# A change to a kernel

A Trainium2 kernel in Tile. Each change is traced through the code before it is run; then its result is given, and at the end why.

## The inputs

From the reference program:

~~~python
kernel_name = 'mk_seq_preln_d4_jaxref_r8_f404c4'
~~~

The reference program's inputs, by name, type and shape:

~~~text
L0_attn_x: float32 [8, 512, 128]
L0_attn_Wq: float32 [128, 128]
L0_attn_gq: float32 [128]
L0_attn_bq: float32 [128]
L0_attn_Wk: float32 [128, 128]
L0_attn_gk: float32 [128]
L0_attn_bk: float32 [128]
L0_attn_Wv: float32 [128, 128]
L0_attn_gv: float32 [128]
L0_attn_bv: float32 [128]
L0_attn_Wp: float32 [128, 128]
L0_attn_bp: float32 [128]
L0_ffn_Wm: float32 [128, 128]
L0_ffn_bm: float32 [128]
L0_ffn_expert_emb: float32 [16, 16]
L0_ffn_W1: float32 [16, 16, 64]
L0_ffn_b1: float32 [16, 64]
L0_ffn_W2: float32 [16, 64, 16]
L0_ffn_b2: float32 [16, 16]
L0_ffn_Wo: float32 [128, 128]
L0_ffn_bo: float32 [128]
L1_attn_w_qkv: float32 [384, 128]
L1_attn_w_out: float32 [128, 128]
L1_ffn_index_b: int32 [256]
L1_ffn_index_t: int32 [256]
L1_ffn_sw1: float32 [64, 128]
L1_ffn_sb1: float32 [64]
L1_ffn_sw2: float32 [64, 128]
L1_ffn_sb2: float32 [64]
L1_ffn_sw3: float32 [128, 64]
L1_ffn_sb3: float32 [128]
L1_ffn_s_ln_g: float32 [64]
L1_ffn_s_ln_b: float32 [64]
L1_ffn_sg_w: float32 [1, 128]
L1_ffn_sg_b: float32 [1]
L1_ffn_eg_w: float32 [8, 128]
L1_ffn_eg_b: float32 [8]
L1_ffn_exp_bias: float32 [8]
L1_ffn_ew1: float32 [8, 64, 128]
L1_ffn_eb1: float32 [8, 64]
L1_ffn_ew2: float32 [8, 64, 128]
L1_ffn_eb2: float32 [8, 64]
L1_ffn_ew3: float32 [8, 128, 64]
L1_ffn_eb3: float32 [8, 128]
L1_ffn_sel_ln_g: float32 [64]
L1_ffn_sel_ln_b: float32 [64]
L2_attn_q_w: float32 [16, 64, 128]
L2_attn_q_b: float32 [16, 1, 64]
L2_attn_k_w: float32 [16, 64, 128]
L2_attn_k_b: float32 [16, 1, 64]
L2_attn_v_w: float32 [16, 64, 128]
L2_attn_v_b: float32 [16, 1, 64]
L2_attn_l_w: float32 [128, 1024]
L2_attn_l_b: float32 [1, 128]
L2_ffn_expert_weights: float32 [1024, 2]
L2_ffn_expert_indices: int32 [1024, 2]
L2_ffn_w1_A: float32 [512, 128]
L2_ffn_w1_B: float32 [512, 512]
L2_ffn_w2_A: float32 [512, 512]
L2_ffn_w2_B: float32 [512, 128]
L3_attn_W1: float32 [128, 128]
L3_attn_W2: float32 [128, 128]
L3_attn_bias: float32 [128]
L3_attn_embeddings_table: float32 [21, 128]
L3_ffn_w_gate: float32 [352, 128]
L3_ffn_w_up: float32 [352, 128]
L3_ffn_w_down: float32 [128, 352]
~~~

## The kernel

This version passes the check below. Parts that the changes do not touch are left out, as marked.

~~~python
from types import SimpleNamespace
from contextlib import ExitStack, contextmanager
import numpy as np
import concourse.bacc as bacc
import concourse.bass as bass
import concourse.tile as tile
from concourse import mybir
from concourse.bass_utils import run_bass_kernel_spmd
F32 = mybir.dt.float32
I32 = mybir.dt.int32
U32 = mybir.dt.uint32
AF = mybir.ActivationFunctionType
ALU = mybir.AluOpType
AX = mybir.AxisListType
P = 128
D = 128
NB = 8
TB = 512
J = TB // P
NT = NB * J
EPS = 1e-5
def _constants():
    p = np.arange(P)
    ident = np.eye(P)
    mask8 = p[:, None] // 8 == p[None, :] // 8
    mask16 = p[:, None] // 16 == p[None, :] // 16
    parts = {
        "ident": ident,
        "mask8": mask8,
        "mask16": mask16,
        "half16": (p[:, None] // 16) % 2 == np.arange(2)[None, :],
        "half64": p[:, None] // 64 == np.arange(2)[None, :],
# ... lines 33 to 41 left out
def _layout(w):
    parts = _constants()
    late = ("ident", "iota8", "iota512")
    blobs = {"c": {k: parts.pop(k) for k in late}, "ce": parts}
    blobs["a0"] = {
        "wq": w["L0_attn_Wq"].T,
        "wk": w["L0_attn_Wk"].T,
        "wv": w["L0_attn_Wv"].T,
        "wp": w["L0_attn_Wp"].T,
# ... lines 51 to 53 left out
    blobs["f0"] = {
# ... lines 55 to 60 left out
        "b2": np.tile(w["L0_ffn_b2"].T, (8, 1)),
# ... lines 62 to 77 left out
    blobs["a2"] = {
# ... lines 79 to 81 left out
        "qb": w["L2_attn_q_b"].reshape(8, P).T,
        "kb": w["L2_attn_k_b"].reshape(8, P).T,
# ... lines 84 to 97 left out
    blobs["l3w"] = {
# ... lines 99 to 101 left out
        "down": w["L3_ffn_w_down"],
# ... lines 103 to 108 left out
    blobs["bc"] = {
# ... lines 110 to 113 left out
        "vb": w["L2_attn_v_b"].reshape(1, 1024),
        "lb": w["L2_attn_l_b"].reshape(1, D),
        "bp": w["L0_attn_bp"][None, :],
        "bo": w["L0_ffn_bo"][None, :],
# ... lines 118 to 120 left out
def _joined(blobs):
    arrays, spans = {}, {}
    for blob, parts in blobs.items():
        at, spans[blob] = 0, {}
# ... lines 125 to 127 left out
        arrays[blob] = np.ascontiguousarray(np.concatenate(list(parts.values()), 1))
    return arrays, spans
def body(ctx, tc, dram, spans, x_in, ib, it, ic, ei, out):
    nc = tc.nc
    const = ctx.enter_context(tc.tile_pool(name="const", bufs=1))
    resid = ctx.enter_context(tc.tile_pool(name="resid", bufs=1))
    stat = ctx.enter_context(tc.tile_pool(name="stat", bufs=3))
    norm = ctx.enter_context(tc.tile_pool(name="norm", bufs=2))
    banks = {}
    @contextmanager
    def psum(tags):
        with tc.tile_pool(
            name="psum", bufs=1, space=bass.MemoryType.PSUM, reuse_waits="tile"
# ... lines 141 to 143 left out
    def bank2():
        return banks["pool"].tile([P, 2, TB], F32, tag="two", name="ps2", bufs=banks["tags"]["two"])
    def bank3():
        return banks["pool"].tile([P, 3, TB], F32, tag="three", name="ps3", bufs=banks["tags"]["three"])
    def bank(tag="one"):
        if tag == "one" and "own" in banks:
            return banks["own"]
        return banks["pool"].tile([P, TB], F32, tag=tag, name="ps1", bufs=banks["tags"][tag])
    early = ExitStack()
    first = early.enter_context(tc.tile_pool(name="first", bufs=1))
    def load(blob, engine, pool=const):
        rows, cols = dram[blob].shape
# ... lines 156 to 158 left out
    x = [resid.tile([P, J, D], F32, tag=f"x{b}", name=f"x{b}") for b in range(NB)]
    c = load("c", nc.scalar)
    c.update(load("ce", nc.scalar, first))
    for b in range(NB):
        nc.sync.dma_start(x[b], x_in[b * TB : (b + 1) * TB, :].rearrange("(j p) d -> p j d", p=P))
    a0 = load("a0", nc.scalar, first)
    rows = load("rows", nc.scalar, first)
    n_bc = dram["bc"].shape[1]
    bc_t = const.tile([P, n_bc], F32, tag="blob_bc", name="blob_bc")
    nc.sync.dma_start(bc_t, dram["bc"].partition_broadcast(P))
    bc = {k: bc_t[:, lo:hi] for k, (lo, hi) in spans["bc"].items()}
    f0 = load("f0", nc.scalar, first)
    l1 = load("l1", nc.sync, first)
    idx_bc = first.tile([P, 2, 256], I32, tag="idx_bc", name="idx_bc")
    idx_col = first.tile([P, 2, 2], I32, tag="idx_col", name="idx_col")
    for k, src in enumerate((ib, it)):
        nc.sync.dma_start(idx_bc[:, k, :], src.partition_broadcast(P))
# ... lines 176 to 179 left out
    f2, a2 = {}, {}
# ... lines 181 to 183 left out
    half = const.tile([P, 64], F32, tag="half", name="half")
    nc.vector.memset(half, -0.5)
    turn = [0]
    def evacuate(dst, src):
        turn[0] ^= 1
        if turn[0]:
            nc.scalar.copy(dst, src)
        else:
            nc.vector.tensor_copy(dst, src)
    def rstd_(t, var):
        nc.gpsimd.tensor_scalar(t, var, EPS, None, ALU.add)
        nc.gpsimd.tensor_tensor(t, t, half[:, : t.shape[-1]], ALU.pow)
    def mm(out_, lhs, rhs, start=True, stop=True):
        nc.tensor.matmul(out_, lhs, rhs, start=start, stop=stop)
    def by_token(terms, bias, width=D, tiles=J, by=None):
        ps = bank()
        pv = ps[:, : tiles * width].rearrange("p (j n) -> p j n", j=tiles)
        n = len(terms)
        for j in range(tiles):
            for i, (lhs, rhs) in enumerate(terms):
                last = bias is None and j == tiles - 1 and i == n - 1
                mm(pv[:, j, :], lhs(j), rhs, start=(j == 0 and i == 0), stop=last)
        if bias is not None:
            n = bias.shape[0]
            mm(
                pv,
                ones if by is None else by,
                bias.unsqueeze(1).to_broadcast([n, tiles, width]),
# ... lines 212 to 215 left out
    def add_to_residual(b, pv):
        nc.vector.tensor_tensor(x[b], x[b], pv, ALU.add)
    def cols(t, j):
        return t[:, j * P : (j + 1) * P]
    def layer0():
        with ExitStack() as st:
            once = st.enter_context(tc.tile_pool(name="f0c", bufs=1))
# ... lines 223 to 230 left out
            G = J * 8
            wide = [P, G, 16]
# ... lines 233 to 265 left out
            def stats(b):
                l0[b]["by"] = stats_of(x[b], J)
            def scale(b):
# ... lines 269 to 283 left out
            def project(b):
                for k, name in enumerate(("wv", "wq", "wk")):
                    ps = bank()
                    mm(ps, a0[name], l0[b]["xt"])
                    nc.scalar.copy(hs[k][:, b, :], ps)
                    nc.vector.bn_stats(bst[k][:, b, :], ps)
# ... lines 290 to 346 left out
            def choice(b):
                d, ex = by_expert(depth, b), by_expert(acc, b)
                place, top, sm = small("place"), small("top"), small("sm")
                eq, one, left = big("eq"), big("one"), big("left")
# ... lines 351 to 389 left out
            with (
                tc.tile_pool(name="a0h", bufs=1) as hp,
                tc.tile_pool(name="a0", bufs=2) as ap,
# ... lines 393 to 438 left out
            wp = st.enter_context(tc.tile_pool(name="f0", bufs=2))
            def spread(b, k):
                gs = wp.tile([P, 4, TB], F32, tag="gs", name="gs", bufs=3)
                src = gates[b].rearrange("(h k e) t -> k h e t", h=8, k=4)[k]
# ... lines 443 to 448 left out
            def first_half(b, e):
# ... lines 450 to 458 left out
                bias = f0["b1"][:, e : e + 1]
# ... lines 460 to 462 left out
            def second_half(b, e, hm, gs):
                po = bank()
# ... lines 465 to 525 left out
            with tc.manual_schedule():
# ... lines 527 to 550 left out
                def first(n):
# ... lines 552 to 600 left out
    def scaled(dst, src, by, n, j0=0):
        nb, rs = by
        for j in range(j0, n):
            nc.scalar.activation(
# ... lines 605 to 607 left out
                bias=nb[:, j : j + 1],
                scale=rs[:, j : j + 1],
            )
    t = [{} for _ in range(NB)]
    def stats(b):
        t[b]["by"] = stats_of(x[b], J)
    def scale(b, part=(0, J)):
# ... lines 615 to 617 left out
    def turned(pool, tag, src, bufs=2):
        ps = bank()
# ... lines 620 to 651 left out
        ps = bank()
# ... lines 653 to 657 left out
    def put_rows(b, pool, engine, tag=None):
        put = pool.tile([P, 4 if tag else 2, TB], F32, tag=tag or "put", name="put")
# ... lines 660 to 665 left out
        ps = bank()
# ... lines 667 to 676 left out
    def layer1():
        with tc.tile_pool(name="l1", bufs=2) as wp, tc.tile_pool(name="l1c", bufs=1) as once:
# ... lines 679 to 689 left out
            def project_q(b):
                pq = bank()
# ... lines 692 to 696 left out
            def project_kv(b):
                pk = bank2()
# ... lines 699 to 722 left out
            def attend(b):
                po = bank2()
# ... lines 725 to 732 left out
                pv = po[:, :, :288].rearrange("p a (j n) -> p a j n", j=2)
# ... lines 734 to 750 left out
            def output(b):
                ot = t[b]["ot"]
                add_to_residual(b, by_token([(lambda j: cols(ot, j), l1["wout"])], None))
# ... lines 754 to 764 left out
            def gated(z, pv, n):
                s = wp.tile([P, J, 64], F32, tag="s", name="s")
                nc.scalar.activation(s[:, :n, :], pv[:, :, :64], AF.Tanh, scale=0.5)
                def rest_of_it():
                    nc.vector.scalar_tensor_tensor(
                        s[:, :n, :], s[:, :n, :], 1.0, pv[:, :, :64], ALU.add, ALU.mult
                    )
                    nc.vector.scalar_tensor_tensor(
                        z, s[:, :n, :], 0.5, pv[:, :, 64:], ALU.mult, ALU.mult
                    )
                return rest_of_it
            def f_product(b):
                fxt = t[b]["fxt"]
                pv = by_token([(lambda j: cols(fxt, j), l1["sw12"])], bc["sb12"], by=top_row)
# ... lines 779 to 796 left out
            def z_turned(zn, i, n, by_vector=False):
# ... lines 798 to 806 left out
                nc.scalar.activation(
# ... lines 808 to 810 left out
                    bias=l1["slb"][:64],
                    scale=l1["slg"][:64],
# ... lines 813 to 815 left out
            def z_out(b):
                zt = zts[b % 2]
                pv = by_token([(lambda j: cols(zt, j), l1["sw3"][:65])], None)
                scaled_add(b, pv, rest)
            def z_out_by_three(b):
                zt = zts[b % 2]
                pv = by_token([(lambda j: cols(zt, j), l1["sw3"][:65])], None)
# ... lines 823 to 837 left out
                    c_["row", m] = row = once.tile([P, D], F32, tag=f"row{m}", name="row")
# ... lines 839 to 841 left out
            def chosen_products():
# ... lines 843 to 845 left out
                    nc.tensor.transpose(cols(ps, m), c_["row", m], ident)
# ... lines 847 to 859 left out
                for m in range(2):
                    two = c_["two"][m]
# ... lines 862 to 869 left out
            def chosen_gates():
                sc = c_["sc"]
                wide = [P, 2, 8]
                biased = once.tile(wide, F32, tag="biased", name="biased")
                c_["one"] = one = once.tile(wide, F32, tag="one", name="one")
# ... lines 875 to 878 left out
                bias = bc["exp_bias"].unsqueeze(1).to_broadcast(wide)
# ... lines 880 to 882 left out
                    at = wp.tile([P, 8], U32, tag="at", name="at")
# ... lines 884 to 896 left out
            def chosen_select():
                for m in range(2):
                    two, s = c_["two"][m], c_["s", m]
# ... lines 900 to 902 left out
                    one = c_["one"][:, m, :].unsqueeze(2).to_broadcast([P, 8, 64])
# ... lines 904 to 957 left out
            def chosen_shared_out():
                pv = by_token([(lambda j: cols(zts[2], j), l1["sw3"][:65])], None, tiles=2)
# ... lines 960 to 963 left out
            def chosen_products_out():
                pts = c_["pts"]
                c_["po"] = po = bank()
                for m in range(2):
                    pom = po[:, m * D : (m + 1) * D]
                    for i in range(4):
                        mm(
# ... lines 971 to 976 left out
                    mm(
# ... lines 978 to 983 left out
            def chosen_out():
                po = c_["po"][:, : 2 * D].rearrange("p (m d) -> p m d", m=2)
                nc.vector.tensor_tensor(val, val, po, ALU.add)
# ... lines 987 to 991 left out
            def chosen_put_product():
                c_["pv"] = put_product(c_["put"])
            def chosen_put():
                scaled_add(0, c_["pv"], inv)
            stages = (
                (f_stats, -3),
                (turn_, 0),
                (lambda b: scale(b, (0, 3 if b > 2 else J)), 1),
# ... lines 1000 to 1002 left out
                (stats, 2),
# ... lines 1004 to 1008 left out
                (output, -2),
                (k_map, 0),
                (lambda b: b > 2 and scale(b, (3, J)), 1),
# ... lines 1012 to 1017 left out
            with tc.manual_schedule():
                nc.scalar.activation(
                    stat.tile([P, J], F32, tag="nb", name="nb")[:, :1], half[:, :1], AF.Exp
# ... lines 1021 to 1032 left out
                for b in range(1, NB):
# ... lines 1034 to 1036 left out
                for i in range(NB):
                    for f, lag in stages:
                        if 0 <= i + lag < NB and (f, i) != (turn_, 0):
# ... lines 1040 to 1042 left out
                output(6)
# ... lines 1044 to 1050 left out
                output(7)
# ... lines 1052 to 1057 left out
                c_["put"] = put_rows(0, wp, nc.vector)
# ... lines 1059 to 1082 left out
                t[5]["gated"]()
# ... lines 1084 to 1088 left out
                t[6]["gated"]()
# ... lines 1090 to 1093 left out
                t[7]["gated"]()
# ... lines 1095 to 1117 left out
                nc.gpsimd.tensor_tensor(
                    x[0], x[0], bc["lb"].unsqueeze(1).to_broadcast([P, J, D]), ALU.add
# ... lines 1120 to 1123 left out
    def fp4_scale(pool, src, blocks, bufs=1, room=None):
        shape = [P, blocks, 16]
        room = room or blocks
        s3 = src.rearrange("p (n k) -> p n k", k=16)
        sc = pool.tile([P, room], F32, tag=f"fsc{room}", name="fsc", bufs=bufs)[:, :blocks]
        rc = pool.tile([P, room], F32, tag=f"frc{room}", name="frc", bufs=bufs)[:, :blocks]
        a = pool.tile([P, room, 16], F32, tag=f"fa{room}", name="fa", bufs=bufs)[:, :blocks, :]
# ... lines 1131 to 1135 left out
        nc.vector.tensor_tensor(a, s3, rc.unsqueeze(2).to_broadcast(shape), ALU.mult)
        return sc, a
    def fp4_round(pool, dst, sc, a, blocks, room=None):
# ... lines 1139 to 1141 left out
        nc.vector.tensor_scalar(
            m.bitcast(I32), a.bitcast(I32), 0x7F800000, None, ALU.bitwise_and
        )
        nc.vector.tensor_scalar(m, m, 1.0, 1.5 * 2.0**22, ALU.max, ALU.mult)
        nc.vector.tensor_tensor(a, a, m, ALU.add)
        nc.vector.tensor_tensor(a, a, m, ALU.subtract)
        nc.gpsimd.tensor_tensor(
            dst.rearrange("p (n k) -> p n k", k=16),
            a,
            sc.unsqueeze(2).to_broadcast(shape),
            ALU.mult,
        )
    wt = {}
    gates2 = tc.dram_tile([8, 2, TB], F32, name="gates2")
    def late():
# ... lines 1157 to 1163 stand in the diff
            def hook(frame, kind):
                for f in steps.pop((frame, kind), ()):
                    f()
            def norm_steps(b, dst, bias=None, part=(0, J)):
                t = {}
                tiles = range(*part)
                js = slice(*part)
                def stats():
                    s6 = stat.tile([P, J, 6], F32, tag="s6", name="s6")
                    t["mv"] = mv = stat.tile([P, J, 2], F32, tag="mv", name="mv")
                    t["rs"] = rs = stat.tile([P, J], F32, tag="rs", name="rs")
                    for j in tiles:
                        nc.vector.bn_stats(s6[:, j, :], x[b][:, j, :])
                    for j in tiles:
                        nc.vector.bn_aggr(mv[:, j, :], s6[:, j, :])
# ... lines 1179 to 1182 left out
                def scale():
                    rs, nb = t["rs"], t["nb"]
                    t["xn"] = xn = norm.tile([P, J, D], F32, tag="xn", name="xn")
                    for j in tiles:
                        nc.scalar.activation(
                            xn[:, j, :],
                            x[b][:, j, :],
                            AF.Identity,
                            bias=nb[:, j : j + 1],
                            scale=rs[:, j : j + 1],
                        )
                    if bias is not None:
                        nc.gpsimd.tensor_tensor(
                            x[b][:, js, :],
                            x[b][:, js, :],
                            bc[bias].unsqueeze(1).to_broadcast([P, len(tiles), D]),
                            ALU.add,
                        )
                def turn_():
                    ps = bank()
# ... lines 1203 to 1205 left out
                return stats, scale, turn_, t
            def new_xt(b):
                def make():
                    xts[b] = wp.tile([P, TB], F32, tag="xt", name="xt")
                    return xts[b]
                return make
            def values(n):
                if n < N:
                    b, cc = divmod(n, 8)
                    ps = bank("c")
                    pv = ps.rearrange("p (j n) -> p j n", j=J)
                    for j in range(J):
                        mm(
                            pv[:, j, :],
                            cols(xts[b], j),
                            cols(a2["v"], cc),
# ... lines 1222 to 1242 stand in the diff
                    sm = wp.tile([P, J, 2], F32, tag="sm", name="sm")
                    vs = wp.tile([P, J, 2, 64], F32, tag="vs", name="vs")
                    exs[n] = ex, sm, vs
                ex, sm, vs = exs[n]
                tiles = (2 * half, 2 * half + 1)
                made = {}
                for kt in tiles:
                    ps = bank2()
                    for i in range(2):
                        r = slice(64 * i, 64 * (i + 1))
                        for m in range(2):
                            at_ = kt * P + 64 * m
                            mm(ps[64 * m : 64 * (m + 1), i, :], k[r, at_ : at_ + 64], q[r, :])
                    nm = wp.tile([P, 2], F32, tag="nm", name="nm", bufs=4)
                    nc.vector.tensor_reduce(nm, ps, AX.X, ALU.max, negate=True)
                    made[kt] = ps, nm
                for kt in tiles:
                    ps, nm = made[kt]
                    ex[kt] = wp.tile([P, 2, TB], F32, tag="ex", name="ex", bufs=7)
                    for i in range(2):
                        nc.scalar.activation(
                            ex[kt][:, i, :],
                            ps[:, i, :],
                            AF.Exp,
                            bias=nm[:, i : i + 1],
                            accum_out=sm[:, kt, i : i + 1],
                        )
                    if kt == tiles[0]:
                        between()
            def weigh(n, half):
                ex, sm, vs = exs[n]
                tiles = slice(2 * half, 2 * half + 2)
                nc.vector.reciprocal(sm[:, tiles, :], sm[:, tiles, :])
                nc.gpsimd.tensor_tensor(
                    vs[:, tiles, :, :],
                    vs_[n][:, tiles, :].rearrange("p j (i n) -> p j i n", i=2),
                    sm[:, tiles, :].unsqueeze(3).to_broadcast([P, 2, 2, 64]),
                    ALU.mult,
                )
            def context(n):
                ex, sm, vs = exs.pop(n)
                ps = bank("c")
                for kt in range(J):
                    for i in range(2):
                        mm(
# ... lines 1288 to 1293 left out
                ct = wp.tile([P, TB], F32, tag="ct", name="ct")
                nc.scalar.copy(ct, ps)
                return ct
            def output(n, ct):
                b, cc = divmod(n, 8)
                if cc == 0:
                    outs[b] = bank("o")
                for j in range(J):
                    mm(
                        cols(outs[b], j),
                        cols(ct, j),
                        cols(a2["l"], cc),
                        start=(cc == 0 and j == 0),
                        stop=(cc == 7 and j == J - 1),
                    )
                if cc == 7 and n < N - 1:
                    add_to_residual(b, outs[b].rearrange("p (j d) -> p j d", j=J))
# ... lines 1311 to 1313 left out
            def fetch(b):
                ges[b] = lp.tile([P, 4, TB], F32, tag="ge", name="ge")
                for i in range(2):
                    nc.sync.dma_start(
                        ges[b][64 * i : 64 * (i + 1), :, :],
                        gates2.rearrange("(c i) b t -> i b c t", i=2)[i, b]
                        .unsqueeze(0)
                        .to_broadcast([64, 4, TB]),
                    )
            def experts(b, xt, meanwhile):
                cg = lp.tile([P, 4, TB], F32, tag="cg", name="cg")
                hms, pcs = {}, {}
                def low(cc):
                    pa = bank()
                    mm(pa, cols(f2["w1a"], cc), xt)
                    a = lp.tile([P, TB], F32, tag="lowa", name="lowa", bufs=2)
                    nc.vector.tensor_copy(a, pa)
                    return a
                def up(cc, a, fs):
                    for f in fs:
                        hms[cc, f] = wp.tile([P, 2, TB], F32, tag="ex", name="hm", bufs=7)
                        p1 = bank2()
                        for i in range(2):
                            r = slice(64 * i, 64 * (i + 1))
                            mm(p1[:, i, :], w1b[r, cc, f * P : (f + 1) * P], a[r, :])
                        nc.scalar.activation(hms[cc, f], p1, AF.Gelu)
                def down(cc, fs):
                    if fs[0] == 0:
                        pcs[cc] = bank("c")
                    for f in fs:
                        for i in range(2):
                            e = 2 * cc + i
                            mm(
                                pcs[cc][64 * i : 64 * (i + 1), :],
                                w2a[:, f, e * 64 : (e + 1) * 64],
                                hms[cc, f][:, i, :],
# ... lines 1350 to 1352 left out
                    if fs[-1] == 3:
                        nc.vector.tensor_tensor(cg[:, cc, :], pcs[cc], ges[b][:, cc, :], ALU.mult)
                a = low(0)
                for cc in range(5):
                    nxt = low(cc + 1) if cc < 3 else None
                    for fs in ((0, 1), (2, 3)):
                        if cc < 4:
                            up(cc, a, fs)
                        if cc == 0 and fs[0] == 0:
                            meanwhile()
                        if cc > 0:
                            down(cc - 1, fs)
# ... lines 1365 to 1367 left out
                def last():
                    ps = bank("c")
                    for j in range(J):
                        for i in range(4):
                            mm(
# ... lines 1373 to 1378 left out
                    add_to_residual(b, ps.rearrange("p (j d) -> p j d", j=J))
                return last
# ... lines 1381 to 1383 left out
            def tap_weights():
                w = lp.tile([P, 4, TB], F32, tag="cg", name="tapw")
                more = lp.tile([P, TB], F32, tag="tapx", name="tapx")
                for k, i in enumerate(turned_taps):
                    part = w[:, k // 4, :] if k < 16 else more
                    tap_w[i] = cols(part, k % 4)
                    yield lambda i=i: nc.scalar.activation(
                        tap_w[i], l3["w2"], AF.Copy, scale=l3["taps"][:, i : i + 1]
                    )
            def shared3(b):
                t = {}
                def xp():
                    if "xp" not in t:
                        t["xp"] = lp.tile([P, pad + TB], F32, tag="xp", name="xp", bufs=2)
# ... lines 1398 to 1404 left out
            def layer3(b, xp, tile_, part=(0, J), conv_bank="one", h_tag="h"):
# ... lines 1406 to 1411 left out
                def block(tag, bufs=1):
                    return lambda: lp.tile([P, TB], F32, tag=tag, name=tag, bufs=bufs)
                def tap(i):
                    return xp()[:, pad - i + lo : pad - i + hi], l3["taps"][:, i : i + 1]
                def conv_v(*taps):
                    acc = tile_("acc", block("acc", 2))[:, lo:hi]
                    for i in taps:
                        src, w = tap(i)
                        if "acc" in t:
                            nc.vector.scalar_tensor_tensor(acc, src, w, acc, ALU.mult, ALU.add)
                        else:
                            nc.vector.tensor_scalar(acc, src, w, None, ALU.mult)
                        t["acc"] = acc
                def conv_s(*taps):
                    for i in taps:
                        src, w = tap(i)
                        if "acs" not in t:
                            t["acs"] = p = tile_("acs", block("acs", 2))[:, lo:hi]
                            nc.scalar.activation(p, src, AF.Copy, scale=w)
                        else:
                            p = block("prod", 3)()[:, :n]
                            nc.scalar.activation(p, src, AF.Copy, scale=w)
                            nc.gpsimd.tensor_tensor(t["acs"], t["acs"], p, ALU.add)
                def conv_p():
                    t["conv"] = ps = bank(conv_bank)
                    for j in range(j0, j1):
                        mm(
# ... lines 1439 to 1444 left out
                def conv_tile(j):
                    if j == j0:
                        t["conv"] = bank(conv_bank)
                    for i in (0, *turned_taps):
                        mm(
# ... lines 1450 to 1466 left out
                def conv_out():
                    if "conv" not in t:
                        conv_p()
                    for j in range(j0, j1):
                        mm(
# ... lines 1472 to 1478 left out
                def quant_x1():
                    src = t2["xn"][:, j0:j1, :].rearrange("p j d -> p (j d)")
                    t["fx"] = fp4_scale(lp, src, n // 16, 1 if whole else 2)
                def quant_x2():
                    t["xq"] = t["fx"][1].rearrange("p n k -> p (n k)")
                    fp4_round(lp, t["xq"], *t["fx"], n // 16)
                def turn_x():
                    ps = bank()
                    for j in range(j1 - j0):
                        nc.tensor.transpose(cols(ps, j), cols(t["xq"], j), ident)
                    t["xt"] = xt = tile_("xt", block("xt3", 2))[:, lo:hi]
                    nc.scalar.copy(xt, ps[:, :n])
                def h_tile():
                    if h_tag == "h":
                        return lp.tile([P, J, I3], F32, tag="h", name="h")
                    wide = lp.tile([P, 4, TB], F32, tag=h_tag, name="h")
                    flat = wide.rearrange("p a t -> p (a t)")
                    return flat[:, : J * I3].rearrange("p (j i) -> p j i", j=J)
                def gated(j, at_end=False, thirds=True):
                    h = tile_("h", h_tile)
                    if not at_end:
                        pg, pu = bank(), bank()
                    else:
                        two = bank2()
                        pg, pu = two[:, 0, :], two[:, 1, :]
                    mm(pg[:, :I3], cols(t["xt"], j - j0), wt["gate"])
                    mm(pu[:, :I3], cols(t["xt"], j - j0), wt["up"])
                    s = lp.tile([P, I3], F32, tag="s", name="s", bufs=2)
                    nc.scalar.activation(s, pg[:, :I3], AF.Tanh, scale=0.5)
                    if at_end and thirds:
                        u = block("prod", 3)()[:, :I3]
                        nc.scalar.activation(u, pu[:, :I3], AF.Copy, scale=0.5)
                    def rest():
                        nc.vector.scalar_tensor_tensor(s, s, 1.0, pg[:, :I3], ALU.add, ALU.mult)
                        if at_end and thirds:
                            nc.gpsimd.tensor_tensor(h[:, j, :], s, u, ALU.mult)
                        else:
                            nc.vector.scalar_tensor_tensor(
                                h[:, j, :], s, 0.5, pu[:, :I3], ALU.mult, ALU.mult
                            )
                    t["rest", j] = rest
                def gated_v(j):
                    t.pop(("rest", j))()
# ... lines 1522 to 1524 left out
                def quant_h1(i):
                    t["fh", i] = fp4_scale(lp, pair(i), 44)
                def quant_h2(i):
                    fp4_round(lp, pair(i), *t["fh", i], 44)
                def quant_h2_tile(i, j):
                    sc, a = t["fh", i]
                    k = slice(22 * j, 22 * (j + 1))
                    h = tile_("h", h_tile)
                    fp4_round(lp, h[:, 2 * i + j, :], sc[:, k], a[:, k, :], 22)
                def turn_h(i):
                    h = tile_("h", h_tile)
                    ht = tile_("ht", lambda: lp.tile([P, J, 3, P], F32, tag="ht", name="ht"))
                    for j in (2 * i, 2 * i + 1):
                        pt = bank()
                        for k, w in chunks:
                            nc.tensor.transpose(
                                pt[:w, k * P : (k + 1) * P], h[:, j, k * P : k * P + w], ident
                            )
                        nc.scalar.copy(
                            ht[:, j, :2, :], pt[:, : 2 * P].rearrange("p (i n) -> p i n", i=2)
                        )
                        nc.scalar.copy(ht[:96, j, 2, :], pt[:96, 2 * P : 3 * P])
                def down():
                    ht = tile_("ht", None)
                    po = bank()
                    for j in range(j0, j1):
                        for k, w in chunks:
                            mm(
                                cols(po, j),
                                ht[:w, j, k, :],
                                wt["down"][:w, k, :],
                                start=(j == j0 and k == 0),
                                stop=(j == j1 - 1 and k == 2),
                            )
                    added(po)
                    nc.sync.dma_start(
                        out[b * TB + lo : b * TB + hi, :].rearrange("(j p) d -> p j d", p=P),
                        x[b][:, j0:j1, :],
                    )
                stats, scale, turn_, _ = norm_steps(
                    b, lambda: xp()[:, pad + lo : pad + hi], "b3", part
# ... lines 1566 to 1619 stand in the diff
            start = [8 * b + (9 if b < 2 else 8) for b in range(NB)]
            experts_after = {}
            for b in range(2):
                made = {}
                def make(made=made):
                    made["xt"] = lp.tile([P, TB], F32, tag="xt3", name="xt3", bufs=2)
                    return made["xt"]
                stats, scale, turn_, _ = norm_steps(b, make)
                at(8 * b + 9, "V", stats)
                at(8 * b + 9, "G", scale)
                at(8 * b + 9, "E", turn_)
                experts_after[8 * b + 9] = (b, made)
            for b in range(NB - 1):
                last = planned(b, start[b])
            weights = []
            at(24, "G", lambda: weights.extend(tap_weights()))
            for k in range(len(turned_taps)):
                at(25 + k, "G", lambda: weights.pop(0)())
            def end():
                xp, tile_ = shared3(NB - 1)
                A, B = (
# ... lines 1641 to 1649 stand in the diff
                    h.added(outs[NB - 1])
                    h.stats()
                L.gated(0, True, False)
                L.gated(1, True, False)
                A.scale()
                A.turn_()
                L.gated_v(0)
                B.scale()
                L.gated(2, True, False)
                L.gated_v(1)
                B.turn_()
                L.gated(3, True, False)
                A.conv_tile(0)
                A.conv_tile(1)
                L.quant_h1(0)
                L.gated_v(2)
                L.quant_h2(0)
                L.gated_v(3)
                L.quant_h1(1)
                A.conv_added()
                A.stats2()
                L.turn_h(0)
                L.quant_h2(1)
                B.conv_tile(2)
                B.conv_tile(3)
                A.scale2()
                A.quant_x1()
                A.quant_x2()
                B.conv_added()
                B.stats2()
                A.turn_x()
                A.gated(0, True)
                B.scale2()
                A.gated(1, True)
                L.turn_h(1)
                A.gated_v(0)
                B.quant_x1()
                A.gated_v(1)
                B.quant_x2()
                L.down()
                keep_clock(6)
                B.turn_x()
                B.gated(2, True)
                B.gated(3, True)
                A.quant_h1(0)
                A.quant_h2(0)
                B.gated_v(2)
                B.gated_v(3)
                keep_clock(8)
                B.quant_h1(1)
                A.turn_h(0)
                B.quant_h2_tile(1, 0)
                B.quant_h2_tile(1, 1)
                A.down()
                keep_clock(22)
                B.turn_h(1)
                B.down()
            def weights_in_frames():
                raw, wq, g_ = {}, {}, {}
                def load_raw():
                    wide = lp.tile([P, 4, TB], F32, tag="cg", name="l3w")
                    flat = wide.rearrange("p a t -> p (a t)")[:, : dram["l3w"].shape[1]]
# ... lines 1712 to 1714 left out
                    for k, name in enumerate(("gate", "up", "down")):
                        wq[name] = q[:, 3 * D * k : 3 * D * (k + 1)]
                def rounded(name):
                    n = I3 if name == "down" else 3 * D
# ... lines 1719 to 1721 left out
                def turned_w(name):
                    ps = bank()
                    w_ = wq[name]
                    if name == "down":
# ... lines 1726 to 1729 left out
                        wt["down"] = const.tile([P, 3, P], F32, tag="wd", name="wd")
                        nc.vector.tensor_copy(
                            wt["down"][:, :2, :], ps[:, : 2 * P].rearrange("p (i n) -> p i n", i=2)
                        )
                        nc.vector.tensor_copy(wt["down"][:96, 2, :], ps[:96, 2 * P : 3 * P])
# ... lines 1735 to 1741 left out
                def gates_by_token():
                    s_ = lp.tile([P, I3], F32, tag="s", name="gk", bufs=2)
# ... lines 1744 to 1747 left out
                    nc.vector.tensor_tensor(
                        g3,
                        c["iota8"].unsqueeze(1).to_broadcast(shape),
                        ef.unsqueeze(2).to_broadcast(shape),
                        ALU.is_equal,
                    )
                    nc.vector.tensor_tensor(
                        g3, g3, raw["ew"].unsqueeze(2).to_broadcast(shape), ALU.mult
# ... lines 1756 to 1761 left out
                def gates_out():
                    pg = bank()
# ... lines 1764 to 1771 left out
                for frame, name in ((1, "gate"), (2, "up"), (4, "down")):
                    at(frame, "V", lambda name=name: rounded(name))
                    at(frame + 1, "E", lambda name=name: turned_w(name))
                at(5, "V", gates_by_token)
                at(6, "E", gates_out)
                at(7, "G", lambda: fetch(0))
            def rows_in(b):
                made = {}
                def fetch_rows():
                    made["rows"] = lp.tile([P, TB], F32, tag="acc", name="rows", bufs=2)
# ... lines 1782 to 1785 left out
                def add():
                    rows_ = made["rows"].rearrange("p (j d) -> p j d", j=J)
                    nc.gpsimd.tensor_tensor(x[b], x[b], rows_, ALU.add)
                return fetch_rows, add
            for b in range(1, NB):
                fetch_rows, add = rows_in(b)
                at(b - 1, "V", fetch_rows)
                at(b - 1, "E", add)
            weights_in_frames()
            with tc.manual_schedule():
                nc.vector.tensor_scalar(qb, a2["qb"], 0.125, None, ALU.mult)
                xts[0] = t[0]["next"]
                queries(0)
                for n in range(N):
                    scores(n, 0, lambda: (n > 0 or (values(0), queries(1)), hook(n, "P")))
                    if n - 1 in experts_after:
                        waiting()
                    hook(n, "V")
                    if n - 1 in exs:
# ... lines 1805 to 1816 stand in the diff
                        eb, made = experts_after[n]
                        kept = []
                        waiting = experts(eb, made["xt"], lambda: kept.append(context(n)))
                        ct = kept[0]
                end()
            assert not steps, steps
    with tc.manual_schedule():
        layer0()
        later = ctx.enter_context(tc.tile_pool(name="later", bufs=1, side="right"))
        f2.update(load("f2", nc.sync, later))
        a2.update(load("a2", nc.sync, later))
        with psum({"two": 2, "one": 4}):
            layer1()
        early.close()
        with psum({"two": 2, "c": 1, "o": 1, "one": 2}):
# ... lines 1832 to 1852 left out
def kernel(**inputs):
    nc, arrays = build(inputs)
    r = run_bass_kernel_spmd(nc, [arrays], core_ids=[0])
    return r.results[0]["out"].reshape(NB, TB, D)
~~~

## The check

Each version is built for the chip and then run in the instruction-level simulator with its race detector on. The run must end, and the outputs must be finite and agree with the reference within bounds. A version can fail by a data race, a semaphore race, a deadlock, NaN or inf, wrong values, a read of memory that it has not written, or a refusal by the build. The simulator fills memory that was never written with NaN and refuses most reads of bytes that still belong to an earlier tile. Tile gives a tile its slot at its first write; tiles of one tag take their slots in the order in which the code first writes them, while other ready work may be reordered; a deadlock over slots is found when the kernel is built.

## Change 1, to the kernel above

~~~diff
--- before.py
+++ after.py
@@ -1157,7 +1157,7 @@
         with tc.tile_pool(name="a2", bufs=2) as wp, tc.tile_pool(name="l3", bufs=1) as lp:
             N = NB * 8
             qb = wp.tile([P, 8], F32, tag="qb", name="qb", bufs=1)
-            xts, vs_, qks, exs, outs = {}, {}, {}, {}, {}
+            xts, vs_, qks, exs, outs, cts = {}, {}, {}, {}, {}, {}
             steps = {}
             def at(frame, hook, *fs):
                 steps.setdefault((frame, hook), []).extend(fs)
@@ -1222,21 +1222,71 @@
                             start=(j == 0),
                             stop=(j == J - 1),
                         )
-                    vs_[n] = v = wp.tile([P, J, P], F32, tag="v", name="v")
-                    bias = cols(bc["vb"], cc).unsqueeze(1).to_broadcast([P, J, P])
-                    nc.vector.tensor_tensor(v, pv, bias, ALU.add)
+                    values_out(n, pv)
+            def values_out(n, pv):
+                vs_[n] = v = wp.tile([P, J, P], F32, tag="v", name="v")
+                bias = cols(bc["vb"], n % 8).unsqueeze(1).to_broadcast([P, J, P])
+                nc.vector.tensor_tensor(v, pv, bias, ALU.add)
             def queries(n):
                 if n < N:
                     b, cc = divmod(n, 8)
                     pk, pq = bank(), bank()
                     mm(pk, cols(a2["k"], cc), xts[b])
                     mm(pq, cols(a2["q"], cc), xts[b])
-                    q = wp.tile([P, TB], F32, tag="q", name="q", bufs=3)
-                    k = wp.tile([P, TB], F32, tag="k", name="k", bufs=3)
-                    nc.scalar.activation(q, pq, AF.Identity, bias=qb[:, cc : cc + 1], scale=0.125)
-                    nc.vector.tensor_scalar(k, pk, a2["kb"][:, cc : cc + 1], None, ALU.add)
-                    qks[n] = q, k
-            def scores(n, half, between):
+                    queries_out(n, pk, pq)
+            def queries_out(n, pk, pq):
+                cc = n % 8
+                q = wp.tile([P, TB], F32, tag="q", name="q", bufs=3)
+                k = wp.tile([P, TB], F32, tag="k", name="k", bufs=3)
+                nc.scalar.activation(q, pq, AF.Identity, bias=qb[:, cc : cc + 1], scale=0.125)
+                nc.vector.tensor_scalar(k, pk, a2["kb"][:, cc : cc + 1], None, ALU.add)
+                qks[n] = q, k
+            def project(n):
+                b, cc = divmod(n + 1, 8)
+                b2, cc2 = divmod(n + 2, 8)
+                bo, co = divmod(n - 1, 8)
+                pk, pq, pv = bank(), bank(), bank("c")
+                pv = pv.rearrange("p (j n) -> p j n", j=J)
+                if co == 0:
+                    outs[bo] = bank("o")
+                po = outs[bo].rearrange("p (j d) -> p j d", j=J)
+                ct, xq, xv = cts.pop(n - 1), xts[b2], xts[b]
+                def wide(ps, w, r, first):
+                    for m in range(2):
+                        at_ = cc2 * P + 64 * m
+                        mm(
+                            ps[64 * m : 64 * (m + 1), :],
+                            a2[w][r, at_ : at_ + 64],
+                            xq[r, :],
+                            start=first,
+                            stop=not first,
+                        )
+                def by_tokens(ps, src, w, r, start, stop):
+                    for j in range(J):
+                        for m in range(2):
+                            at_ = j * P + 64 * m
+                            mm(
+                                ps[64 * m : 64 * (m + 1), j, :],
+                                src[r, at_ : at_ + 64],
+                                w[r, :],
+                                start=start and j == 0,
+                                stop=stop and j == J - 1,
+                            )
+                low, high = slice(0, 64), slice(64, P)
+                wl, wv = cols(a2["l"], co), cols(a2["v"], cc)
+                wide(pk, "k", low, True)
+                by_tokens(po, ct, wl, high, co == 0, False)
+                wide(pq, "q", low, True)
+                by_tokens(pv, xv, wv, high, True, False)
+                wide(pk, "k", high, False)
+                by_tokens(po, ct, wl, low, False, co == 7)
+                wide(pq, "q", high, False)
+                by_tokens(pv, xv, wv, low, False, True)
+                queries_out(n + 2, pk, pq)
+                if co == 7:
+                    add_to_residual(bo, po)
+                values_out(n + 1, pv)
+            def scores(n, half, between=lambda: None):
                 q, k = qks[n]
                 if half == 0:
                     ex = {}
@@ -1566,54 +1616,62 @@
                 )
                 stats2, scale2, _, t2 = norm_steps(b, None, None, part)
                 return SimpleNamespace(**{k: v for k, v in locals().items() if callable(v)})
-            early_q = set()
             def planned(b, f0_):
                 s = layer3(b, *shared3(b))
-                soon = b < 2 or b == NB - 2
-                z = 9 - soon
+                soon = b < 2
+                last_one = b == NB - 2
+                w = int(b == NB - 3)
+                z = 10 - soon
                 plan = [
-                    (1, "V", s.stats) if b < 2 else (0, "E", s.stats),
+                    (1, "V", s.stats) if soon else (0, "E", s.stats),
                     (1, "G", s.scale),
                     (1, "E", s.turn_),
-                    (2, "V", lambda: s.conv_v(1, 2, 3, 4)),
+                    (2, "V", lambda: s.conv_v(1, 2, 3)),
                     (2, "G", lambda: s.conv_s(6, 7)),
                     (2, "E", lambda: s.conv_s(8, 9, 10)),
-                    (2, "E", lambda: s.conv_v(5)),
+                    (3, "V", lambda: s.conv_v(4, 5)),
                     (3, "G", lambda: s.conv_s(11, 12)),
                     (3, "E", lambda: s.conv_s(13, 14, 15)),
                     (4, "G", lambda: s.conv_s(16, 17)),
                     (4, "E", lambda: s.conv_s(18, 19, 20)),
                     (5, "V", s.join),
-                    (5, "E", s.conv_out),
-                    (5, "E", s.stats2),
-                    (6, "G", s.scale2),
-                    (6, "E", s.quant_x1) if soon else (7, "V", s.quant_x1),
-                    (z - 1, "V", s.quant_x2),
-                    (z - 1, "E", s.turn_x),
                 ]
-                for j in range(J):
-                    if b > 0 and j > 0:
-                        early_q.add(f0_ + z + j)
-                        plan.append((z + j, "E", lambda j=j: s.gated(j)))
-                        plan.append((z + j + 1, "V", lambda j=j: s.gated_v(j)))
-                    else:
+                if last_one:
+                    plan += [
+                        (5, "E", s.conv_out),
+                        (5, "E", s.stats2),
+                        (6, "G", s.scale2),
+                        (6, "E", s.quant_x1),
+                        (7, "V", s.quant_x2),
+                        (7, "E", s.turn_x),
+                    ]
+                else:
+                    plan += [
+                        (6, "P", s.conv_out),
+                        (6, "V", s.stats2),
+                        (6, "E", s.scale2),
+                        (7, "V", s.quant_x1),
+                        (7, "E", s.quant_x2) if soon else (8, "V", s.quant_x2),
+                        (z - 1, "P", s.turn_x),
+                    ]
+                    for j in range(J):
                         plan.append((z + j, "P", lambda j=j: s.gated(j)))
                         plan.append((z + j, "V", lambda j=j: s.gated_v(j)))
-                plan += [
-                    (z + 2, "V", lambda: s.quant_h1(0)),
-                    (z + 3, "V", lambda: s.quant_h2(0)),
-                    (z + 4, "V", lambda: s.quant_h1(1)),
-                    (z + 5, "V", lambda: s.quant_h2(1)),
-                    (z + 5, "P", lambda: s.turn_h(0)),
-                    (z + 6, "P", lambda: s.turn_h(1)),
-                    (z + 6, "E", s.down),
-                ]
+                    plan += [
+                        (z + 2, "V", lambda: s.quant_h1(0)),
+                        (z + 3, "V", lambda: s.quant_h2(0)),
+                        (z + 4, "V", lambda: s.quant_h1(1)),
+                        (z + 5 - w, *"VE"[w], lambda: s.quant_h2(1)),
+                        (z + 5 - w, "P", lambda: s.turn_h(0)),
+                        (z + 6 - w, "P", lambda: s.turn_h(1)),
+                        (z + 7 - 2 * w, "E", s.down),
+                    ]
                 for frame, kind, f in plan:
                     at(f0_ + frame, kind, f)
                 return s
             for b in range(1, NB):
                 stats, scale, turn_, _ = norm_steps(b, new_xt(b), "lb")
-                n = max(8 * b - 10, 3)
+                n = max(8 * b - 8, 3)
                 at(n, "V", stats)
                 at(n + 1, "G", scale)
                 at(n + 1, "E", turn_)
@@ -1641,9 +1699,6 @@
                     layer3(NB - 1, xp, tile_, (2 * i, 2 * i + 2), "co"[i], "ge") for i in range(2)
                 )
                 L = last
-                f = start[NB - 2]
-                for key in [k for k in steps if k[0] >= f + 8]:
-                    del steps[key]
                 ct = context(N - 1)
                 output(N - 1, ct)
                 for h in (A, B):
@@ -1805,12 +1860,15 @@
                         ct = context(n - 1)
                     weigh(n, 0)
                     hook(n, "G")
-                    scores(n, 1, lambda: queries(n + 2) if n in early_q else None)
-                    if n not in early_q:
+                    scores(n, 1)
+                    if 0 < n < N - 2:
+                        cts[n - 1] = ct
+                        project(n)
+                    else:
                         queries(n + 2)
-                    if n > 0:
-                        output(n - 1, ct)
-                    values(n + 1)
+                        if n > 0:
+                            output(n - 1, ct)
+                        values(n + 1)
                     weigh(n, 1)
                     hook(n, "E")
                     if n in experts_after:
~~~

### Trace

1. Hunks in order.
- H1 adds the dict `cts`; no instruction.
- H2 splits `values_out` and `queries_out` out unchanged (`cc` becomes `n % 8`). It adds `project(n)`: PSUM tags "one" (two tiles), "c" and "o", with 64×64 matmuls on operand partitions 0:64 or 64:128 and output partitions `64*m`. `between` gets a default.
- H3 rewrites `planned`: `early_q` goes, frames move, block 6 stops at `turn_x`, block 5 gets `w = 1`. The layer-2 norm start becomes `max(8 * b - 8, 3)`.
- H4 removes the deletion of late `steps` in `end`.
- H5 calls `project(n)` for `0 < n < N - 2` and the old sequence otherwise.

2. Matmul flags in `project`. Is any partial sum cleared? The Trainium skill, "PSUM — Partial Sum Buffer", states that a start matmul clears the written-bits of the whole bank on the quadrants it writes, and that a matmul without start overwrites where the bit is clear.
- `pk`: the low pass has `start=True` for m=0 (partitions 0-63) and m=1 (64-127), disjoint quadrants. The high pass adds. The contraction covers all 128 rows.
- `pv`: the high pass starts at j=0 for both m. Tiles j=1..3 find clear bits and overwrite. The low pass adds on every j.
- `po`: start only at `co == 0`, j=0, for both m; everything later adds, and stop comes at `co == 7`.
- Shapes: `src[r, at_ : at_ + 64]` is [64,64], `w[r, :]` is [64,128], the output is [64,128]. Both operands start on the same partition, and the output starts at 0 or 64.
The sums are complete.

3. Mixing `output` and `project` on "o". n=1 gives `bo, co` = 0, 0 and allocates `outs[0]`. The last `project` is n=61: `divmod(60, 8)` = (7, 4). n=62 runs `output(61)` (cc 5), n=63 `output(62)`, and `end` runs `output(63)` with the stop. These have `start` false and add over all 128 partitions, where the bits are set. `add_to_residual(bo, po)` fires at n=8, 16, … 56 for blocks 0..6, the same frames as before.

4. Row tiles into one bank. Each of `pk`, `pq`, `pv`, `po` is now written first from one row half and then from the other, on the same quadrants and the same columns. The issue order is pk-low (2 matmuls), po-high (8), pq-low (2), pv-high (8), pk-high (2), po-low (8), pq-high (2), pv-low (8).
- The same PSUM page states that different row tiles cannot access one bank at the same time, that software must synchronise them, and that such a pair raises a collision or gives silently wrong sums.
- The kernel's earlier row tiling keeps the halves apart: `mm(ps[64 * m : 64 * (m + 1), i, :], k[r, ...], q[r, :])` sends row half `i` to bank `i` of a `bank2()`. `project` does not.
- Tile gives two TensorE instructions queue order only, and no printed line in `project` places a wait between the halves.

5. Does the interleaving keep same-bank pairs apart? The Trainium skill, "TensorE: Matmul & The Clock Gate", states that matmuls start and end in program order, while those on different row groups overlap with starts a few ns apart.
- `pk`: between pk-low and pk-high lie 18 matmuls. Two of them, pq-low, use the same array tiles as pk-low, and the 16 high ones use the tiles pk-high needs. `pq` likewise has 18 between.
- `po`: between po-high and po-low lie pq-low (2), pv-high (8) and pk-high (2). `pv` likewise has 12 between.
- Across frames, po-low of n and po-high of n+1 have the score matmuls between them.
In-order starts and ends do not state that an earlier matmul has ended before a later one on other rows starts. Reuse of the same array tile makes it likely on silicon. Whether the detector accepts separation by intervening matmuls, the Trainium skill does not say. No semaphore on the page orders the pairs within one `project`, so the suspicion stays open as a PSUM bank conflict, first at n=1 with pk-high against pk-low.

6. `xts` timing. `project(n)` reads `xts[(n+2)//8]`, so `xts[b]` is first needed at n = 8b−2. It is made at frame 8b−7, hook "E" (b=1: frame 4, needed at 6). Tag "xt" has 2 slots. `xts[b-2]` was last read as `xv` at n = 8b−10, before frame 8b−7; `xts[0]` is `t[0]["next"]`. The norm of block b at frame 8b−8 comes after the row add at frame b−1 (b=7: 48 against 6). The slot is free when it is wanted.

7. Slots within `project`.
- "one" has 2 slots. `pk` and `pq` are live together, as in `queries`, and are read by `queries_out`.
- "c" has 1 slot. `context(n - 1)` is evacuated by `nc.scalar.copy(ct, ps)` before `pv` is written.
- After `experts` at n=9, `waiting()` runs at n=10 before `project(10)`, and `ct = kept[0]` supplies `cts[9]`.
- "v" has 2 slots. v(n+1) replaces v(n−1), last read in `weigh(n-1, 1)`.
- q and k have 3 slots for n, n+1 and n+2.
No cycle appears.

8. The plan, with starts 9, 17, 24, 32, 40, 48, 56.
- Hook order in a frame is P, V, G, E.
- b=0, z=9: conv_out 15P, stats2 15V, scale2 15E, quant_x1 16V, quant_x2 16E, turn_x 17P, gated 18..21P, down 25E. Each producer precedes its reader.
- quant_h1(0) at z+2 needs h tiles 0 and 1, finished at z+1 V. quant_h1(1) at z+4 follows gated_v(3) at z+3.
- b=5, z=10, w=1: `*"VE"[1]` gives "E". quant_h2(0) 61V, quant_h1(1) 62V, turn_h(0) 62P, quant_h2(1) 62E, turn_h(1) 63P, down 63E.
- b=6 ends at 63E. No key exceeds frame 63, so `assert not steps` holds without H4's deletion.

9. Single-slot tiles across blocks.
- Up to block 4, `h` for block b is last read at start+16 P, and block b+1 first writes it at start+8+10.
- b=1 to 2: last read at 17+15=32, next write at 34.
- The fp4 scratch for x (32 blocks) and for h (44) uses different tags. For b up to 5, block b−1 finishes quant_h2(1) at +7 from block b's start, before block b's quant_h1(0) at +12.
- `gated` at "P" takes both "one" banks, and `gated_v` at "V" frees them before `project`. `turn_h` and `conv_out` evacuate by themselves; the tail of `conv_out` is left out.
- Tag "xn" has 2 slots. scale2 of block 2 writes at 30E and is read at 31V. The layer-2 xn is written and read at frames 25 and 33, and the layer-3 xn likewise at start+1. At most two are live.
- The "xt3" tile for the experts at 17E sits beside block 0's tile from 17P, two slots; the one made at 9E was consumed in frame 9.
The rescheduling yields no fault.

10. Weighing. Flags, shapes, indices and slots close. The one open item is steps 4 and 5: each of four banks takes matmul writes from both row halves with only TensorE queue order between them, 12 to 18 matmuls apart. A pass would rest on that spacing counting as order, which no printed line secures. The forecast is a PSUM bank conflict reported in the first `project`, with a pass as the second possibility.

Verdict before the run: it fails with a data race (chance of passing: 42 in 100).

### Result

The version failed with a data race.

~~~text
PsumBankConflict: PSUM bank conflict (core 0): PE WRITE(ps1_5453) and the earlier PE WRITE(ps1_5453) both use PSUM bank 0, partitions 0-31, and nothing orders them: the earlier instruction is PE instruction #1828 and engine PE is only synchronized with PE instructions through #1819. PSUM collision: two Tensor Engine matmuls from different row tiles (stationary operands at SBUF partitions 0 and 64, tiling mode 64x64) write the same PSUM bank quadrant (partitions 0-63 and 0-63) without ordering. The PE array runs different row tiles of one tiling mode concurrently; on trn2 this is NRT error 1004 (PSUM_COLLISION) at 4 or more fp32 columns per matmul and silently wrong sums at 1-2 columns.
Prior Instruction I-5457 :  PE Matmult out=[dt.float32@ps1_5453_set:[[512, 64], [1, 512]]] in=[dt.float32@xt_5262_set:[[512, 64], [1, 512]], dt.float32@blob_a2_3808_set+1408:[[4112, 64], [1, 64]]] start_tensor_calc=True stop_tensor_calc=False tile_size=(64, 64) tile_position=(0, 0) 
Current Instruction I-5477 :  PE Matmult out=[dt.float32@ps1_5453_set:[[512, 64], [1, 512]]] in=[dt.float32@xt_5262_set+32768:[[512, 64], [1, 512]], dt.float32@blob_a2_3808_set+264576:[[4112, 64], [1, 64]]] start_tensor_calc=False stop_tensor_calc=True tile_size=(64, 64) tile_position=(64, 0) 
~~~

## Trying a fix

Steps 4 and 5 found this. Tile `ps1_5453` is `pk`: I-5457, PE #1828, is its low pass, and I-5477 its high pass, 20 later. PE is synchronized only through #1819. Every bank in `project` needs one row tile; spare banks for the halves do not exist.

~~~diff
--- before.py
+++ after.py
@@ -1252,15 +1252,13 @@
                 po = outs[bo].rearrange("p (j d) -> p j d", j=J)
                 ct, xq, xv = cts.pop(n - 1), xts[b2], xts[b]
-                def wide(ps, w, r, first):
+                def wide(ps, w):
                     for m in range(2):
                         at_ = cc2 * P + 64 * m
                         mm(
                             ps[64 * m : 64 * (m + 1), :],
-                            a2[w][r, at_ : at_ + 64],
-                            xq[r, :],
-                            start=first,
-                            stop=not first,
+                            a2[w][:, at_ : at_ + 64],
+                            xq,
                         )
-                def by_tokens(ps, src, w, r, start, stop):
+                def by_tokens(ps, src, w, start, stop):
                     for j in range(J):
                         for m in range(2):
@@ -1268,19 +1266,14 @@
                             mm(
                                 ps[64 * m : 64 * (m + 1), j, :],
-                                src[r, at_ : at_ + 64],
-                                w[r, :],
+                                src[:, at_ : at_ + 64],
+                                w,
                                 start=start and j == 0,
                                 stop=stop and j == J - 1,
                             )
-                low, high = slice(0, 64), slice(64, P)
                 wl, wv = cols(a2["l"], co), cols(a2["v"], cc)
-                wide(pk, "k", low, True)
-                by_tokens(po, ct, wl, high, co == 0, False)
-                wide(pq, "q", low, True)
-                by_tokens(pv, xv, wv, high, True, False)
-                wide(pk, "k", high, False)
-                by_tokens(po, ct, wl, low, False, co == 7)
-                wide(pq, "q", high, False)
-                by_tokens(pv, xv, wv, low, False, True)
+                wide(pk, "k")
+                by_tokens(po, ct, wl, co == 0, co == 7)
+                wide(pq, "q")
+                by_tokens(pv, xv, wv, True, True)
                 queries_out(n + 2, pk, pq)
                 if co == 7:
~~~

Each matmul in `project` now contracts all 128 rows and keeps its 64-column tile, the form `down` in `experts` already uses, so one bank never receives two row tiles. Column halves write disjoint quadrants, and start and stop still fall once per group. Bank counts stay unchanged, and the build had already passed. The remaining risk is a fault after the first `project` that the stopped run hid, likely in the rescheduled layer 3 plan. Chance of passing: 86 in 100.

The patched version passed the check.

The pass confirms that whole-row contractions in `project` remove the reported fault and that the plan holds in the simulator; the patched version was not run on a chip. The patch cures the fault but gives up the row halves and any overlap between them; the 64-column tiles, the order `pk`, `po`, `pq`, `pv` and the new frames stay, while the second pass over each bank is gone. "Every bank in `project` needs one row tile" is too strong: two row tiles with a wait between them would also be ordered.

## Why change 1 failed

The rule comes from the Trainium skill, "PSUM — Partial Sum Buffer": software must synchronise different row tiles that write one bank, and queue order is not that. Before the change, `queries`, `output` and `values` contracted all 128 rows, so each bank had one row tile.

On a chip, overlap would give error 1004. Whether writes 12 to 18 matmuls apart overlap there is not run.

The trace in hindsight. Step 4 decided it, and step 5 named the likely pair, pk-high against pk-low. Step 2 is wrong in one phrase: for `po` not "everything later adds", since at `co == 0` the high pass finds clear bits at j=1..3 and overwrites, as the step says for `pv`; the sum is still complete. Step 9's general frames for `h` do not fit block 0, whose last read is at 24P with the next write at 26V; its conclusion holds. Its general frames for the fp4 scratch of `h` do not fit b=1 either: block 0 finishes `quant_h2(1)` at 23V, which is +6 for block 1, and block 1's `quant_h1(0)` is at +11; the order still holds. The counts 18, 18, 12 and 12 recount correctly, as do the frames in steps 3, 6 and 8.

The result settles step 5's doubt: the detector does not accept intervening matmuls as order. The `pq`, `po` and `pv` pairs were not reported, because the run stopped at the first conflict; the patched version has no row halves in `project`, so these pairs are gone. The pass supports steps 6 to 9 in the simulator only. Step 9 rested on left-out lines for the tail of `conv_out`.

To carry over. When a change lets different row tiles of one tiling mode write the same quadrant of one PSUM bank, whether they accumulate or not, check that a semaphore wait or an explicit drain orders the later write after the completion of the earlier one. Other matmuls placed between them are not such a wait.
